# Residual rows of the third layer norm moved from an SBUF staging room to the first half of PSUM bank 0

A Trainium2 kernel in raw Bass, reviewed for correctness before it was run.

## The reference

~~~python
import numpy as np
import jax
import jax.numpy as jnp
def _softmax(x, axis=-1):
    return jax.nn.softmax(x, axis=axis)
def _gelu(x):
    return jax.nn.gelu(x, approximate=True)
def _silu(x):
    return jax.nn.silu(x)
def _sigmoid(x):
    return jax.nn.sigmoid(x)
def _layernorm(x, axis=-1, eps=1e-05):
    m = jnp.mean(x, axis=axis, keepdims=True)
    v = jnp.var(x, axis=axis, keepdims=True)
    return (x - m) / jnp.sqrt(v + eps)
def _scatter_add(tgt, idx, src, axis=0):
    return tgt.at[idx].add(src)
def _segment_sum(src, seg, n):
    return jax.ops.segment_sum(src, seg, n)
kernel_name = 'mk_seq_postln_d2_jaxref_r8_fa47ae'
def setup_inputs(seed: int=0):
    np.random.seed(seed)
    _w = jnp.asarray
    def _L0_attn_setup():
        import jax, jax.numpy as jnp
        import numpy as np
        B, L, H, I, K, G = (2, 512, 128, 256, 4, 8)
        EPS = 1e-05
        def _layernorm(x, g, b):
            m = x.mean(-1, keepdims=True)
            v = jnp.var(x, axis=-1, keepdims=True)
            return (x - m) * jax.lax.rsqrt(v + EPS) * g + b
        key = jax.random.key(seed)
        ks = jax.random.split(key, 8)
        s = 0.02
        return {'hidden_states': jax.random.normal(ks[0], (B, L, H), jnp.float32), 'in_proj_w': jax.random.normal(ks[1], (2 * I, H), jnp.float32) * s, 'conv_w': jax.random.normal(ks[2], (I, I // G, K), jnp.float32) * s, 'conv_b': jax.random.normal(ks[3], (I,), jnp.float32) * s, 'ln_g': jnp.ones((I,), jnp.float32), 'ln_b': jnp.zeros((I,), jnp.float32), 'fc_w': jax.random.normal(ks[4], (H, I), jnp.float32) * s, 'fc_b': jnp.zeros((H,), jnp.float32), 'cproj_w': jax.random.normal(ks[5], (I, H), jnp.float32) * s, 'cproj_b': jnp.zeros((I,), jnp.float32), 'out_w': jax.random.normal(ks[6], (H, I), jnp.float32) * s}
    _L0_attn_in = _L0_attn_setup()
    def _L0_ffn_setup():
        import jax, jax.numpy as jnp
        import numpy as np
        TOP_K = 2
        def _route(x2d, gate_w, num_experts, top_k):
            scores = jax.nn.softmax((x2d @ gate_w.T).astype(jnp.float32), axis=1)
            top_scores, sel = jax.lax.top_k(scores, top_k)
            sel_flat = sel.reshape(-1)
            counts = jnp.bincount(sel_flat, length=num_experts)
            order = jnp.argsort(sel_flat, stable=True)
            top_scores_sorted = top_scores.reshape(-1)[order]
            token_idx = order // top_k
            return (top_scores_sorted, token_idx, counts)
        def _grouped_swiglu(xr, w1, w2, w3, eid):
            out = jnp.zeros((xr.shape[0], w2.shape[-1]), dtype=xr.dtype)
            for e in range(w1.shape[0]):
                xe = jnp.where((eid == e)[:, None], xr, 0.0)
                h = jax.nn.silu(xe @ w1[e]) * (xe @ w3[e])
                out = out + h @ w2[e]
            return out
        key = jax.random.key(seed)
        ks = jax.random.split(key, 5)
        bs, slen, dim, hidden, E = (2, 256, 128, 352, 8)
        x = jax.random.normal(ks[0], (bs, slen, dim), dtype=jnp.float32)
        gate_w = jax.random.normal(ks[1], (E, dim), dtype=jnp.float32) * 0.02
        w1 = jax.random.normal(ks[2], (E, dim, hidden), dtype=jnp.float32) * 0.02
        w2 = jax.random.normal(ks[3], (E, hidden, dim), dtype=jnp.float32) * 0.02
        w3 = jax.random.normal(ks[4], (E, dim, hidden), dtype=jnp.float32) * 0.02
        return {'x': x, 'gate_w': gate_w, 'w1': w1, 'w2': w2, 'w3': w3}
    _L0_ffn_in = _L0_ffn_setup()
    def _L1_attn_setup():
        import jax, jax.numpy as jnp
        import numpy as np
        B, N, D = (4, 512, 128)
        H, M = (16, 32)
        DH = D // H
        def _feature_map(t, omega):
            t_omega = jnp.einsum('bhnd,dm->bhnm', t, omega)
            norm_sq = 0.5 * jnp.sum(t * t, axis=-1, keepdims=True)
            return jnp.exp(t_omega - norm_sq)
        key = jax.random.key(seed)
        ks = jax.random.split(key, 6)
        x = jax.random.normal(ks[0], (B, N, D), dtype=jnp.float32)
        Wqkv = jax.random.normal(ks[1], (D, 3 * D), dtype=jnp.float32) * 0.02
        bqkv = jnp.zeros((3 * D,), dtype=jnp.float32)
        Wout = jax.random.normal(ks[2], (D, D), dtype=jnp.float32) * 0.02
        bout = jnp.zeros((D,), dtype=jnp.float32)
        omega = jax.random.normal(ks[3], (DH, M), dtype=jnp.float32)
        return {'x': x, 'Wqkv': Wqkv, 'bqkv': bqkv, 'Wout': Wout, 'bout': bout, 'omega': omega}
    _L1_attn_in = _L1_attn_setup()
    def _L1_ffn_setup():
        import jax, jax.numpy as jnp
        import numpy as np
        D_IN, D_HID = (128, 512)
        def _ternary(key, shape):
            return jax.random.randint(key, shape, -1, 2).astype(jnp.float32)
        def _tlin(x, w, s):
            return jnp.einsum('bsi,oi->bso', x, w) * s
        key = jax.random.key(seed)
        ks = jax.random.split(key, 12)
        inv = lambda fan: 1.0 / np.sqrt(fan).astype(np.float32)
        return {'x': jax.random.normal(ks[0], (4, 256, D_IN), dtype=jnp.float32), 'w1_w': _ternary(ks[1], (D_HID, D_IN)), 'w1_s': jax.random.uniform(ks[2], (D_HID,), dtype=jnp.float32) * inv(D_IN), 'w2_w': _ternary(ks[3], (D_HID, D_IN)), 'w2_s': jax.random.uniform(ks[4], (D_HID,), dtype=jnp.float32) * inv(D_IN), 'h1_w': _ternary(ks[5], (D_HID, D_HID)), 'h1_s': jax.random.uniform(ks[6], (D_HID,), dtype=jnp.float32) * inv(D_HID), 'h2_w': _ternary(ks[7], (D_HID, D_HID)), 'h2_s': jax.random.uniform(ks[8], (D_HID,), dtype=jnp.float32) * inv(D_HID), 'w3_w': _ternary(ks[9], (D_IN, D_HID)), 'w3_s': jax.random.uniform(ks[10], (D_IN,), dtype=jnp.float32) * inv(D_HID)}
    _L1_ffn_in = _L1_ffn_setup()
    _d = {'L0_attn_hidden_states': _L0_attn_in['hidden_states'], 'L0_attn_in_proj_w': _L0_attn_in['in_proj_w'], 'L0_attn_conv_w': _L0_attn_in['conv_w'], 'L0_attn_conv_b': _L0_attn_in['conv_b'], 'L0_attn_ln_g': _L0_attn_in['ln_g'], 'L0_attn_ln_b': _L0_attn_in['ln_b'], 'L0_attn_fc_w': _L0_attn_in['fc_w'], 'L0_attn_fc_b': _L0_attn_in['fc_b'], 'L0_attn_cproj_w': _L0_attn_in['cproj_w'], 'L0_attn_cproj_b': _L0_attn_in['cproj_b'], 'L0_attn_out_w': _L0_attn_in['out_w'], 'L0_ffn_gate_w': _L0_ffn_in['gate_w'], 'L0_ffn_w1': _L0_ffn_in['w1'], 'L0_ffn_w2': _L0_ffn_in['w2'], 'L0_ffn_w3': _L0_ffn_in['w3'], 'L1_attn_Wqkv': _L1_attn_in['Wqkv'], 'L1_attn_bqkv': _L1_attn_in['bqkv'], 'L1_attn_Wout': _L1_attn_in['Wout'], 'L1_attn_bout': _L1_attn_in['bout'], 'L1_attn_omega': _L1_attn_in['omega'], 'L1_ffn_w1_w': _L1_ffn_in['w1_w'], 'L1_ffn_w1_s': _L1_ffn_in['w1_s'], 'L1_ffn_w2_w': _L1_ffn_in['w2_w'], 'L1_ffn_w2_s': _L1_ffn_in['w2_s'], 'L1_ffn_h1_w': _L1_ffn_in['h1_w'], 'L1_ffn_h1_s': _L1_ffn_in['h1_s'], 'L1_ffn_h2_w': _L1_ffn_in['h2_w'], 'L1_ffn_h2_s': _L1_ffn_in['h2_s'], 'L1_ffn_w3_w': _L1_ffn_in['w3_w'], 'L1_ffn_w3_s': _L1_ffn_in['w3_s']}
    _x0 = _d['L0_attn_hidden_states']
    _d['L0_attn_hidden_states'] = jax.random.normal(jax.random.fold_in(jax.random.key(seed), 1), (8, 256, 128), dtype=_x0.dtype)
    del _x0
    return _d
def reference(L0_attn_hidden_states, L0_attn_in_proj_w, L0_attn_conv_w, L0_attn_conv_b, L0_attn_ln_g, L0_attn_ln_b, L0_attn_fc_w, L0_attn_fc_b, L0_attn_cproj_w, L0_attn_cproj_b, L0_attn_out_w, L0_ffn_gate_w, L0_ffn_w1, L0_ffn_w2, L0_ffn_w3, L1_attn_Wqkv, L1_attn_bqkv, L1_attn_Wout, L1_attn_bout, L1_attn_omega, L1_ffn_w1_w, L1_ffn_w1_s, L1_ffn_w2_w, L1_ffn_w2_s, L1_ffn_h1_w, L1_ffn_h1_s, L1_ffn_h2_w, L1_ffn_h2_s, L1_ffn_w3_w, L1_ffn_w3_s):
    def _L0_attn_ref(hidden_states, in_proj_w, conv_w, conv_b, ln_g, ln_b, fc_w, fc_b, cproj_w, cproj_b, out_w):
        import jax, jax.numpy as jnp
        import numpy as np
        B, L, H, I, K, G = (2, 512, 128, 256, 4, 8)
        EPS = 1e-05
        def _layernorm(x, g, b):
            m = x.mean(-1, keepdims=True)
            v = jnp.var(x, axis=-1, keepdims=True)
            return (x - m) * jax.lax.rsqrt(v + EPS) * g + b
        p = hidden_states @ in_proj_w.T
        h, gate = (p[..., :I], p[..., I:])
        gate = jax.nn.silu(gate)
        hc = jnp.transpose(h, (0, 2, 1))
        conv = jax.lax.conv_general_dilated(hc, conv_w, window_strides=(1,), padding=[(K - 1, 0)], feature_group_count=G, dimension_numbers=('NCH', 'OIH', 'NCH'))
        conv = conv + conv_b[None, :, None]
        h = jnp.transpose(conv, (0, 2, 1)) * gate
        residual = h
        hn = _layernorm(h, ln_g, ln_b)
        m = jax.nn.silu(hn @ fc_w.T + fc_b) @ cproj_w.T + cproj_b
        h = m + residual
        return h @ out_w.T
    def _L0_ffn_ref(x, gate_w, w1, w2, w3):
        import jax, jax.numpy as jnp
        import numpy as np
        TOP_K = 2
        def _route(x2d, gate_w, num_experts, top_k):
            scores = jax.nn.softmax((x2d @ gate_w.T).astype(jnp.float32), axis=1)
            top_scores, sel = jax.lax.top_k(scores, top_k)
            sel_flat = sel.reshape(-1)
            counts = jnp.bincount(sel_flat, length=num_experts)
            order = jnp.argsort(sel_flat, stable=True)
            top_scores_sorted = top_scores.reshape(-1)[order]
            token_idx = order // top_k
            return (top_scores_sorted, token_idx, counts)
        def _grouped_swiglu(xr, w1, w2, w3, eid):
            out = jnp.zeros((xr.shape[0], w2.shape[-1]), dtype=xr.dtype)
            for e in range(w1.shape[0]):
                xe = jnp.where((eid == e)[:, None], xr, 0.0)
                h = jax.nn.silu(xe @ w1[e]) * (xe @ w3[e])
                out = out + h @ w2[e]
            return out
        bs, slen, dim = x.shape
        E, top_k = (gate_w.shape[0], TOP_K)
        x2d = x.reshape(bs * slen, dim)
        top_scores, token_idx, counts = _route(x2d, gate_w, E, top_k)
        routed_in = (x2d[token_idx].astype(jnp.float32) * top_scores[:, None]).astype(x.dtype)
        Tr = bs * slen * top_k
        eid = jnp.repeat(jnp.arange(E), counts, total_repeat_length=Tr)
        routed_out = _grouped_swiglu(routed_in, w1, w2, w3, eid)
        out = jnp.zeros((bs * slen, dim), dtype=x.dtype).at[token_idx].add(routed_out)
        return out.reshape(bs, slen, dim)
    def _L1_attn_ref(x, Wqkv, bqkv, Wout, bout, omega):
        import jax, jax.numpy as jnp
        import numpy as np
        B, N, D = (4, 512, 128)
        H, M = (16, 32)
        DH = D // H
        def _feature_map(t, omega):
            t_omega = jnp.einsum('bhnd,dm->bhnm', t, omega)
            norm_sq = 0.5 * jnp.sum(t * t, axis=-1, keepdims=True)
            return jnp.exp(t_omega - norm_sq)
        b, n, d = x.shape
        qkv = x @ Wqkv + bqkv
        q, k, v = jnp.split(qkv, 3, axis=-1)
        def to_heads(t):
            return t.reshape(b, n, H, DH).transpose(0, 2, 1, 3)
        q, k, v = (to_heads(q), to_heads(k), to_heads(v))
        q_prime = _feature_map(q, omega)
        k_prime = _feature_map(k, omega)
        k_sum = jnp.sum(k_prime, axis=2)
        denominator = jnp.einsum('bhnm,bhm->bhn', q_prime, k_sum)[..., None]
        k_v = jnp.einsum('bhnm,bhnd->bhmd', k_prime, v)
        numerator = jnp.einsum('bhnm,bhmd->bhnd', q_prime, k_v)
        out = numerator / (denominator + 1e-06)
        out = out.transpose(0, 2, 1, 3).reshape(b, n, d)
        return out @ Wout + bout
    def _L1_ffn_ref(x, w1_w, w1_s, w2_w, w2_s, h1_w, h1_s, h2_w, h2_s, w3_w, w3_s):
        import jax, jax.numpy as jnp
        import numpy as np
        D_IN, D_HID = (128, 512)
        def _ternary(key, shape):
            return jax.random.randint(key, shape, -1, 2).astype(jnp.float32)
        def _tlin(x, w, s):
            return jnp.einsum('bsi,oi->bso', x, w) * s
        h = jax.nn.silu(_tlin(x, w1_w, w1_s)) * _tlin(x, w2_w, w2_s)
        h = jax.nn.gelu(_tlin(h, h1_w, h1_s), approximate=False)
        h = jax.nn.gelu(_tlin(h, h2_w, h2_s), approximate=False)
        return _tlin(h, w3_w, w3_s)
    x = L0_attn_hidden_states
    x = _layernorm(x + _L0_attn_ref(x, L0_attn_in_proj_w, L0_attn_conv_w, L0_attn_conv_b, L0_attn_ln_g, L0_attn_ln_b, L0_attn_fc_w, L0_attn_fc_b, L0_attn_cproj_w, L0_attn_cproj_b, L0_attn_out_w), axis=-1)
    x = _layernorm(x + _L0_ffn_ref(x, L0_ffn_gate_w, L0_ffn_w1, L0_ffn_w2, L0_ffn_w3), axis=-1)
    x = _layernorm(x + _L1_attn_ref(x, L1_attn_Wqkv, L1_attn_bqkv, L1_attn_Wout, L1_attn_bout, L1_attn_omega), axis=-1)
    x = _layernorm(x + _L1_ffn_ref(x, L1_ffn_w1_w, L1_ffn_w1_s, L1_ffn_w2_w, L1_ffn_w2_s, L1_ffn_h1_w, L1_ffn_h1_s, L1_ffn_h2_w, L1_ffn_h2_s, L1_ffn_w3_w, L1_ffn_w3_s), axis=-1)
    return x
_drawn_inputs = setup_inputs
def setup_inputs(seed=0):
    import zlib
    import numpy as np
    out = dict(_drawn_inputs(seed))
    spreads = {'L0_attn_ln_g': (1.0, 0.2),
     'L0_attn_ln_b': (0.0, 0.1),
     'L0_attn_fc_b': (0.0, 0.1),
     'L0_attn_cproj_b': (0.0, 0.1),
     'L1_attn_bqkv': (0.0, 0.1),
     'L1_attn_bout': (0.0, 0.1)}
    factors = {}
    for name, (base, spread) in spreads.items():
        noise = np.random.default_rng([zlib.crc32(name.encode()), seed]).standard_normal(out[name].shape)
        drawn = base * np.exp(spread * noise) if base else spread * noise
        out[name] = jnp.asarray(drawn.astype(out[name].dtype))
    for name, factor in factors.items():
        out[name] = (out[name] * factor).astype(out[name].dtype)
    return out
~~~

## The kernel before

This version passed the check below.

Parts that the change does not touch are left out, as marked.

~~~python
import numpy as np
import concourse.bass as bass
from concourse import mybir
from contextlib import ExitStack
P = 128
BATCHES, SEQ, D = 8, 256, 128
TOKENS = BATCHES * SEQ
TILES = SEQ // P
INNER, TAPS, GROUPS = 256, 4, 8
PAD = TAPS - 1
EXPERTS, TOP_K, HIDDEN = 8, 2, 352
HIDDEN_TILES = -(-HIDDEN // P)
SLOT_TILES = TOKENS * TOP_K // P + EXPERTS - 1
DUMMY_TILES = EXPERTS - 1
FULL_AFTER = ((4, 9), (6, 6))
AHEAD = sum(n for _, n in FULL_AFTER)
PHASE_ENDS = [b for b, _ in FULL_AFTER] + [TOKENS // 256]
PHASE_TILES = [n for _, n in FULL_AFTER] + [SLOT_TILES - AHEAD]
PHASE_FIRST = [sum(PHASE_TILES[:k]) for k in range(len(PHASE_TILES))]
PHASES = len(PHASE_TILES)
STEP_K = TILES * TOP_K
WIDE = D + 2
AT_SCORE, AT_DEST = D, D + 1
ANSWERS = TOKENS * TOP_K + (EXPERTS + DUMMY_TILES) * P
RING = 11
EARLY_BATCHES = 4
FIRST_TILES = TOKENS // BATCHES * EARLY_BATCHES * TOP_K // P + EXPERTS - 1 - FULL_AFTER[0][1]
FIRST_END = AHEAD + FIRST_TILES
REGION = TOKENS + P
ROWS = EXPERTS * REGION + DUMMY_TILES * P
HEADS, FEATS = 16, 32
HEAD_DIM = D // HEADS
GROUP_HEADS = P // FEATS
HEAD_GROUPS = HEADS // GROUP_HEADS
FF = 512
FF_TILES = FF // P
ATTENTION_STEPS, MLP_LAG = 12, 3
EARLY = 2
FLY = 3
EPS = 1e-5
ROUTE_BANK = (6, 6, 6, 6, 6, 6, 6, 7)
AT_RANK = SEQ + 32
AT_COUNT = AT_RANK + TILES * EXPERTS
TABLE_STEPS = 16
SPLIT_AT = (15, 17, 19, 21, 27, 29, 31, 33)
EXPERTS_AT = {0: (0, 1), 1: (2, 3), 2: (4, 5), 3: (6,), 4: (7,)}
LOW_FIRST = {2: 2, 3: 4, 4: 6, 5: 7}
LOW_LAST = {1: (0, 1), 2: (3,), 3: (5,)}
C_IDENT, C_BEFORE, C_KVMASK = 0, P, 2 * P
C_IOTA = C_KVMASK + 2 * FEATS
C_BASE = C_IOTA + EXPERTS
C_UPTO = C_BASE + EXPERTS
C_TILE = C_UPTO + EXPERTS * EXPERTS
C_ROW = C_TILE + SLOT_TILES
MEMSETS = 5
C_TINY = C_ROW + SLOT_TILES
C_DEST = C_TINY + 1
C_SPLIT = C_DEST + BATCHES * TILES * TOP_K
C_ALL = C_SPLIT + 3
# ... lines 60 to 76 left out
def build(nc, A, out):
    fp32, f32r, bf16 = mybir.dt.float32, mybir.dt.float32r, mybir.dt.bfloat16
    u32, i32 = mybir.dt.uint32, mybir.dt.int32
    ALU, ACT, AX = mybir.AluOpType, mybir.ActivationFunctionType, mybir.AxisListType
    ctx = ExitStack()
    with ctx:
        def sb(name, shape, dt=fp32):
            return ctx.enter_context(nc.sbuf_tensor("sb_" + name, shape, dt))
        def sems(prefix, names):
            return {n: ctx.enter_context(nc.semaphore(f"{prefix}_{n}")) for n in names.split()}
        routed = nc.dram_tensor("routed", [ROWS, WIDE], fp32).ap()
        answers = nc.dram_tensor("answers", [ANSWERS, D], fp32).ap()
# ... lines 89 to 154 left out
        res_of, stats_of, mv_of, rstd_of = (res, work[:, 2, SEQ:]), (stats, stats_odd), (mv, mv_odd), (rstd, rstd_odd)
        stats_h = sb("stats_h", [P, TILES, 6])
        mv_h = sb("mv_h", [P, TILES, 2])
        veps_h = sb("veps_h", [P, TILES])
        rstd_hs = sb("rstd_hs", [P, 2, TILES])
        rstd_h = rstd_hs[:, 0, :]
        top = sb("top", [P, TILES, EXPERTS])
        top_at = sb("top_at", [P, TILES, EXPERTS], u32)
# ... lines 163 to 181 left out
        upto_2 = sb("upto_2", [P, 1 + 2 * EXPERTS])
        region_2 = sb("region_2", [P, 2 * EXPERTS])
        step_2 = sb("step_2", [P, 2 * EXPERTS])
        expert_i = sb("expert_i", [P, max(PHASE_TILES)], i32)
        region_step = sb("region_step", [P, EXPERTS])
        first_rows = sb("first_rows", [P, max(PHASE_TILES)])
        skip_rows = sb("skip_rows", [P, EXPERTS])
        past, past_rows = (work[:, 3, n * SEQ:n * SEQ + max(PHASE_TILES[:-1]) * EXPERTS].rearrange("p (t e) -> p t e", e=EXPERTS) for n in range(2))
        past_2, past_rows_2 = (work[:, n, 0:PHASE_TILES[-1] * 2 * EXPERTS].rearrange("p (t r) -> p t r", r=2 * EXPERTS) for n in (3, 1))
        ends = sb("ends", [P, EXPERTS], i32)
        expert_f = sb("expert_f", [P, max(PHASE_TILES)])
        start_f = sb("start_f", [P, max(PHASE_TILES)])
        expert_t = sb("expert_t", [P, SLOT_TILES], i32)
        start_t = sb("start_t", [P, SLOT_TILES], i32)
        rooms = (FLY * HIDDEN_TILES * P, FLY * HIDDEN_TILES * P, FLY * HIDDEN, RING * WIDE, TILES * D, FF_TILES * D)
        starts = [sum(rooms[:n]) for n in range(len(rooms) + 1)]
        stage = sb("stage", [P, max(EXPERTS * 2 * HIDDEN, starts[-1])])
        w13 = stage[:, 0:EXPERTS * 2 * HIDDEN].rearrange("p (e c) -> p e c", e=EXPERTS)
        hid_room, hidT_room, act1_room, rows_in, f_res, ff_out = (stage[:, a:b] for a, b in zip(starts, starts[1:]))
        rows_in = rows_in.rearrange("p (j d) -> p j d", d=WIDE)
        ff_out = ff_out.rearrange("p (j d) -> p j d", d=D)
        rT_hi, rT_lo = sb("rT_hi", [P, FLY, P], f32r), sb("rT_lo", [P, FLY, P], f32r)
        rows_ahead = xT_in[:, :, :].rearrange("p b t -> p (b t)")[:, 0:AHEAD * WIDE].rearrange("p (j d) -> p j d", d=WIDE)
        def routed_row(t):
            return rows_ahead[:, t, :] if t < AHEAD else rows_in[:, (t - AHEAD) % RING, :]
        hid, hidT = (r.rearrange("p (j f) -> p j f", j=FLY) for r in (hid_room, hidT_room))
        act1 = act1_room[:, 0:FLY * HIDDEN].rearrange("p (j f) -> p j f", j=FLY)
        got_last = w2[:, :, :, :].rearrange("p e h d -> p (e h d)").rearrange("p (n t k d) -> p n t k d", t=TILES, k=TOP_K, d=D)
        def got(b):
            return got_first[:, b, :, :, :] if b < EARLY_BATCHES else got_last[:, b - EARLY_BATCHES, :, :, :]
        x_kept = rows_by_k[:, :, :, 0, 0:D]
        kvT = hT[:, 0, 1, :].rearrange("p (g c) -> p g c", c=2 * FEATS)
        sum1 = work[:, 0, 0:SEQ].rearrange("p (t d) -> p t d", d=D)
        res2_of = (res, work[:, 0, SEQ:])
        v_rooms = room(xT_in)[:, :, SEQ:].rearrange("p (n t) (g c) -> p n t g c", t=TILES, c=2 * FEATS)
        x2T = work[:, 1, SEQ:]
        rden, att = work[:, 2, SEQ:], work[:, 3, 0:SEQ]
        x2_hi, x2_lo = ([w[:, n, 0:SEQ] for n in range(2)] for w in (xT_hi, xT_lo))
        st = room(x_in)[:, :, 0:SEQ]
        kp = hidT_room[:, 0:TILES * HEADS * FEATS].rearrange("p (t f) -> p t f", t=TILES)
        qp = act1_room[:, 0:HEAD_GROUPS * SEQ].rearrange("p (g t) -> p g t", t=SEQ)
        def over(parts, first, n, k):
            return parts[:, :, :].rearrange("p e c -> p (e c)")[:, first:first + n * k].rearrange("p (n k) -> p n k", k=k)
        x3T_hi, x3T_lo = (over(w, 0, BATCHES, SEQ) for w in (w13_hi, w13_lo))
        a_hi, a_lo = (over(w, TOKENS, FF_TILES, SEQ) for w in (w13_hi, w13_lo))
        g_hi, g_lo = (over(w, TOKENS + FF_TILES * SEQ, FF_TILES, SEQ) for w in (w13_hi, w13_lo))
        def g_rooms(b):
            return (x3T_hi[:, 0:FF_TILES, :], x3T_lo[:, 0:FF_TILES, :]) if isinstance(b, int) and b == BATCHES - 1 else (g_hi, g_lo)
        st_hi, st_lo = (over(w, TOKENS + 2 * FF_TILES * SEQ, 4, SEQ) for w in (w13_hi, w13_lo))
        fi_hi, fi_lo = (over(w, 0, 2, FF) for w in (front_hi, front_lo))
        f_silu = work[:, 0:2, :].rearrange("p n (m t) -> p (n m) t", t=SEQ)
        f_a, f_g = room(x_in)[:, :, 0:SEQ], room(x_in)[:, :, SEQ:]
        f_last = room(xT_in)[:, :, 0:SEQ]
        f_out = work[:, 2, 0:TILES * D]
        odd = sb("odd", [P, 2 * FF_TILES + 1])
        odd_any = sb("odd_any", [P, 2 * FF_TILES + 1])
        odd_i = sb("odd_i", [FEATS, 1], i32)
        ps = ctx.enter_context(nc.psum_tensor("ps", [P, 8, 512], fp32))
        in_bank, opening_bank = (1, 2, 3, 1), (1, 2, 6, 7)
        front_ps = (ps[:, 0:2, :], ps[:, 2:4, :])
        def first_bank(i, m):
            return opening_bank[m] if isinstance(i, int) and i == 0 else in_bank[m]
        def half_bank(bank, m):
            return ps[:, bank + m % 2, m // 2 * SEQ:(m // 2 + 1) * SEQ]
        def second_bank(b, m):
            return ps[:, 4 + (m + 2) % 4, 0:SEQ] if isinstance(b, int) and b == 0 else half_bank(4, m)
        ld = sems("ld", "const bias front x_first x conv w13_a w13_b w2 att ff ff_h0 ff_h1")
        wt = sems("wt", "before memset hid_zero conv_mm front_hi front_lo fc_g conv_b3 cproj_bb small_mm small out_b3 zero_rows moe_hi moe_lo att_hi att_lo ff_hi ff_lo fi_hi fi_lo ff_out odd_any odd_mm odd_i")
        g0 = sems("g0", "x_hi x_lo front gate h mv rstd pre tr pre_tr hT fc mid out res"
                  " mv1 rstd1 x1 kept x1_tr x1T logits choice below exps weigh score"
                  " rank_mm added place row carry sent_0 sent_1 sent_2")
        sent_of = [g0[f"sent_{k}"] for k in range(PHASES)]
        carrier = sems("carrier", "dve pool")
        tb = sems("tb", "ends step ready rest")
        mo = sems("mo", "tr hi lo up act1 hid hid_tr hidT down out stored_ahead")
        mo_out = [ctx.enter_context(nc.semaphore(f"mo_stored{j}")) for j in range(FLY)]
        mo_in = [ctx.enter_context(nc.semaphore(f"mo_loaded{j}")) for j in range(FLY)]
        at_got = [ctx.enter_context(nc.semaphore(f"at_got{b}")) for b in range(BATCHES)]
        at = sems("at", "ones sum1 res mv rstd x2 tr x2T lo qk st st_hi st_lo v_mm v_tok"
                  " kf kp qf qp kv_mm kv nd rden att out bout3 tiny3"
                  " res3 mv3 rstd3 x3 tr3 x3_hi x3_lo")
        ff = sems("ff", "in_mm silu act a_hi a_lo g1 g_hi g_lo g2 h1_mm h2_mm out_mm res mv rstd out stored")
        block = ctx.enter_context(nc.Block())
        def loaded(engine, table, first, count, most):
            return nc.values_load_multi_w_load_instructions(table[0:1, bass.ds(first, count)], engines=(engine,),
                                                            min_val=0, max_val=most, skip_runtime_bounds_check_because="the table is built within these bounds")[1]
        @block.sync
        def _(sp):
            for tile, src in ((w_h, "w_h"), (conv_bd, "conv_bd")):
                sp.dma_start(tile[:, :, :], A[src]).then_inc(ld["front"], 16)
            sp.dma_start(xT_in[:, 0, :], A["xT"][:, 0, :]).then_inc(ld["x_first"], 16)
            for tile, src in ((fc_wT, "fc_wT"), (cproj, "cproj"), (out_wT, "out_wT")):
                sp.dma_start(tile[:, :, :], A[src]).then_inc(ld["conv"], 16)
            sp.dma_start(xT_in[:, 1:, :], A["xT"][:, 1:, :]).then_inc(ld["x"], 16)
            sp.dma_start(x_in[:, :, :], A["x_tok"]).then_inc(ld["x"], 16)
            for half, sem in enumerate((ld["w13_a"], ld["w13_b"])):
                part = slice(half * EXPERTS // 2, (half + 1) * EXPERTS // 2)
                sp.dma_start(w13[:, part, :], A["w13"][:, part, :]).then_inc(sem, 16)
            sp.dma_start(w2[:, :, :, :], A["w2"]).then_inc(ld["w2"], 16)
            sp.dma_start(routed[EXPERTS * REGION:ROWS, :], A["pad"][EXPERTS * P:, :]).then_inc(wt["zero_rows"], 16)
            for tile, src in ((qk_w, "qk_w"), (omega, "omega")):
                sp.dma_start(tile[:, :, :], A[src]).then_inc(ld["att"], 16)
            for tile, src in ((qk_b, "qk_b"), (wv, "wv"), (bv, "bv"), (wout, "wout"), (bout, "bout")):
                sp.dma_start(tile[:, :], A[src]).then_inc(ld["att"], 16)
            sp.dma_start(ff_s[:, :, :], A["ff_s"]).then_inc(ld["ff"], 16)
            sp.dma_start(ff_out_s[:, :], A["ff_out_s"]).then_inc(ld["ff"], 16)
            sp.wait_ge(wt["conv_mm"], 2)
            sp.dma_start(ff_in[:, :, :], A["ff_in"]).then_inc(ld["ff"], 16)
            def load_rows(first, count):
                start = loaded(mybir.EngineType.SP, start_t, first, count, ROWS - P)
                for k in range(count):
                    t = first + k
                    wait(sp, mo["tr"], t - FLY + 1)
                    if t >= AHEAD:
                        v = t - AHEAD
                        wait(sp, mo_out[(v - RING) % FLY], 16 * ((v - RING) // FLY + 1))
                    sp.dma_start(routed_row(t), routed[bass.ds(start[k], P), :]).then_inc(mo_in[t % FLY], 16)
            def pads(first, count):
                end = loaded(mybir.EngineType.SP, ends, first, count, EXPERTS * REGION)
                for k in range(count):
                    e = first + k
# ... lines 303 to 348 left out
        def _(pool):
# ... lines 350 to 354 left out
            def inverse_root(sem_mv, sem, n, mv_, veps_, rstd_, tiles):
                pool.wait_ge(sem_mv, 2 * n)
                wait(pool, sem, 2 * n - 2)
                nc.gpsimd.tensor_tensor(veps_[:, 0:tiles], mv_[:, 0:tiles, 1], eps[:, 0:tiles], ALU.add).then_inc(sem, 1)
                pool.wait_ge(sem, 2 * n - 1)
                for t in range(0, tiles, TILES):
# ... lines 361 to 373 left out
            def norm_root(b):
                if live(b, BATCHES):
                    wait(pool, g0["pre"], b - 1)
                    inverse_root(g0["mv"], g0["rstd"], b + 1, mv_h, veps_h, rstd_hs[:, b % 2, :], TILES)
            def first_root(b):
                if live(b, BATCHES):
# ... lines 380 to 459 left out
            def answers_sum(b):
                if live(b, BATCHES):
                    pool.wait_ge(at_got[b], 16)
                    wait(pool, at["res"], b)
                    nc.gpsimd.tensor_tensor(sum1[:, :, :], got(b)[:, :, 0, :], got(b)[:, :, 1, :], ALU.add).then_inc(at["sum1"], 1)
            def low_x2(b):
                if live(b, BATCHES):
# ... lines 467 to 478 left out
            def x3_root(b):
                if live(b, BATCHES):
                    inverse_root(at["mv3"], at["rstd3"], b + 1, mv_h, veps_h, rstd_h, TILES)
            def attention_step(s):
                answers_sum(s)
# ... lines 484 to 758 left out
        def _(dve):
            V = nc.vector
            def by_tile(rows):
                return rows.rearrange("p (t d) -> p t d", d=D)
            def split(hi, lo, src, sem_hi, sem_lo, n):
# ... lines 764 to 770 left out
            def row_moments(stats_, mv_, tiles, sem, n):
# ... lines 772 to 775 left out
                last.then_inc(sem, 1)
            def moments(src, stats_, mv_, tiles, width, sem, n):
                row_sums(src, stats_, tiles, width, sem)
                row_moments(stats_, mv_, tiles, sem, n)
            def normalise(dst, src, mv_, rstd_, tiles, width, sem):
# ... lines 781 to 784 left out
                last.then_inc(sem, 1)
            def normalise_rows(b, src, mv_, rstd_, sem):
                for t in range(TILES):
                    last = V.scalar_tensor_tensor(x_kept[:, b, t, :], src[:, t * D:(t + 1) * D], mv_[:, t, 0:1],
                                                  rstd_[:, t:t + 1].to_broadcast([P, D]), ALU.subtract, ALU.mult)
                last.then_inc(sem, 1)
# ... lines 791 to 832 left out
            def small_weights():
                dve.wait_ge(wt["small_mm"], 4)
                V.scalar_tensor_tensor(fc_g[:, :, :], ps[:, 2, 0:D].unsqueeze(1).to_broadcast([P, 2, D]), -1.0 / INNER, fc_g[:, :, :],
                                       ALU.mult, ALU.add).then_inc(wt["fc_g"], 1)
                V.tensor_copy(mid_out[:, :], ps[:, 4, 0:D]).then_inc(wt["small"], 1)
                V.tensor_tensor(fc_bias[:, :], ps[:, 6, 0:1], fc_b[:, :], ALU.add).then_inc(wt["small"], 1)
                split3(out_b3[:, :], ps[:, 5, 0:D], out_bias, b_part[:, 0:D], b_rest[:, 0:D], wt["out_b3"])
            iota = const[:, C_IOTA:C_IOTA + EXPERTS]
# ... lines 841 to 864 left out
            def mark_both(b):
                dve.wait_ge(g0["choice"], 4 * b + 3)
                wait(dve, g0["rank_mm"], b)
                V.tensor_tensor(either[:, :, :], by_choice[:, :, 0, :], by_choice[:, :, 1, :], ALU.add).then_inc(g0["choice"], 1)
            def add_first(b):
                dve.wait_ge(g0["choice"], 4 * b + 4)
                wait(dve, g0["carry"], b)
                V.tensor_tensor(earlier[:, 1, :], earlier[:, 0, :], either[:, 0, :], ALU.add).then_inc(g0["added"], 1)
            count_ps = [ps[:, n, AT_COUNT:AT_COUNT + EXPERTS] for n in ROUTE_BANK]
            def read_counts(b):
                phase = PHASE_ENDS.index(b + 1)
                if phase == 0:
                    dve.wait_ge(wt["before"], 10)
                    V.tensor_scalar(need_i[:, :], count_ps[b], float(P - 1), None, ALU.add).then_inc(tb["rest"], 1)
                else:
                    dve.wait_ge(tb["step"], TABLE_STEPS * phase)
                if b == BATCHES - 1:
                    V.tensor_tensor(ends[:, :], count_ps[b], base, ALU.add).then_inc(tb["ends"], 1)
                V.tensor_scalar(n_tiles_i[:, :], count_ps[b], float(P - 1) if b == BATCHES - 1 else 0.0, None, ALU.add).then_inc(tb["step"], 1)
            tri = const[:, C_UPTO:C_UPTO + EXPERTS * EXPERTS].rearrange("p (a b) -> p a b", b=EXPERTS)
            def share_tiles(phase):
# ... lines 886 to 898 left out
            def list_tiles(phase):
# ... lines 900 to 902 left out
                V.tensor_tensor(past[:, 0:n, :], upto[:, 1:].unsqueeze(1).to_broadcast([P, n, EXPERTS]),
                                const[:, C_TILE:C_TILE + n].unsqueeze(2).to_broadcast([P, n, EXPERTS]), ALU.is_le).then_inc(tb["step"], 1)
                V.scalar_tensor_tensor(skip_rows[:, :], share[:, :], -float(P), region_step[:, :], ALU.mult, ALU.add).then_inc(tb["step"], 1)
                dve.wait_ge(tb["step"], at + 2)
                V.tensor_tensor(past_rows[:, 0:n, :], past[:, 0:n, :], skip_rows[:, :].unsqueeze(1).to_broadcast([P, n, EXPERTS]),
# ... lines 908 to 913 left out
                dve.wait_ge(tb["step"], at + 5)
                V.tensor_tensor(start_t[:, mine], start_f[:, 0:n], first_rows[:, 0:n], ALU.add).then_inc(tb["ready"], 1)
                V.tensor_tensor(taken[:, 0:EXPERTS], taken[:, 0:EXPERTS], share[:, :], ALU.add).then_inc(tb["step"], 1)
                dve.wait_ge(tb["step"], at + 6)
                V.tensor_tensor(region_step[:, :], taken[:, 1:EXPERTS + 1], taken[:, 0:EXPERTS], ALU.subtract).then_inc(tb["step"], 1)
                dve.wait_ge(tb["ready"], phase + 1)
                V.tensor_scalar(first_rows[:, :], const[:, C_TILE:C_TILE + max(PHASE_TILES)], taken[:, 0:1], float(P), ALU.add,
                                ALU.mult).then_inc(tb["step"], 1)
                dve.wait_ge(tb["step"], at + 7)
                V.tensor_scalar(region_step[:, :], region_step[:, :], float(P), float(REGION), ALU.mult, ALU.add).then_inc(tb["step"], 1)
            def first_shares():
                dve.wait_ge(tb["rest"], 1)
# ... lines 926 to 931 left out
                dve.wait_ge(tb["rest"], 4)
                V.tensor_tensor(taken[:, EXPERTS:2 * EXPERTS], taken[:, 0:EXPERTS], first_share[:, :], ALU.add).then_inc(tb["rest"], 1)
            def first_steps():
                dve.wait_ge(tb["rest"], 5)
# ... lines 936 to 941 left out
                dve.wait_ge(tb["rest"], 9)
                V.scalar_tensor_tensor(step_2[:, :], step_2[:, :], float(P), region_2[:, :], ALU.mult, ALU.add).then_inc(tb["rest"], 1)
            def share_rest():
                at = TABLE_STEPS * (PHASES - 1)
# ... lines 946 to 951 left out
                V.tensor_tensor(upto_p[:, :, :], tri, share[:, :].unsqueeze(1).to_broadcast([P, EXPERTS, EXPERTS]), ALU.mult).then_inc(tb["step"], 1)
                V.scalar_tensor_tensor(step_2[:, EXPERTS:], share[:, :], -float(P), step_2[:, EXPERTS:], ALU.mult, ALU.add).then_inc(tb["step"], 1)
                dve.wait_ge(tb["step"], at + 4)
                V.reduce_sum(upto_2[:, EXPERTS + 1:], upto_p[:, :, :], axis=AX.X).then_inc(tb["step"], 1)
                dve.wait_ge(tb["step"], at + 6)
                V.tensor_scalar(upto_2[:, EXPERTS + 1:], upto_2[:, EXPERTS + 1:], upto_2[:, EXPERTS:EXPERTS + 1], None, ALU.add).then_inc(tb["step"], 1)
            def list_rest():
                at, n, regions = TABLE_STEPS * (PHASES - 1) + 7, PHASE_TILES[-1], 2 * EXPERTS
# ... lines 960 to 972 left out
                V.tensor_scalar(expert_t[:, mine], expert_i[:, 0:n], EXPERTS - 1, None, ALU.bitwise_and)
                V.tensor_tensor(start_t[:, mine], start_f[:, 0:n], first_rows[:, 0:n], ALU.add).then_inc(tb["ready"], 1)
            def place(b):
                dve.wait_ge(g0["rank_mm"], b + 1)
                if b + 1 in PHASE_ENDS:
                    read_counts(b)
                V.tensor_tensor(rank_of[:, :, :].rearrange("p (t k) e -> p t k e", k=TOP_K), by_choice,
                                rank_ps[b].unsqueeze(2).to_broadcast([P, TILES, TOP_K, EXPERTS]),
                                ALU.mult).then_inc(g0["place"], 1)
                V.tensor_tensor(earlier[:, 0, :], earlier[:, 1, :], either[:, 1, :], ALU.add).then_inc(g0["carry"], 1)
                dve.wait_ge(g0["place"], b + 1)
                with nc.allow_low_precision(reason="one term of the sum is a whole number, the rest are zero"):
# ... lines 985 to 993 left out
            def weigh_and_place(b):
# ... lines 995 to 1003 left out
                V.reciprocal(rdenom[:, :], denom[:, :]).then_inc(g0["weigh"], 1)
                V.tensor_tensor(earlier[:, 0, :], earlier[:, 1, :], either[:, 1, :], ALU.add).then_inc(g0["carry"], 1)
                dve.wait_ge(g0["place"], b + 1)
                with nc.allow_low_precision(reason="one term of the sum is a whole number, the rest are zero"):
# ... lines 1008 to 1033 left out
            def residual(b):
                dve.wait_ge(g0["out"], b + 1)
                wait(dve, g0["x1"], b - 1)
                if b == 0:
                    dve.wait_ge(ld["x"], 32)
                V.tensor_tensor(res_of[b % 2][:, 0:SEQ], ps[:, 7, 0:SEQ], x_in[:, b, :], ALU.add).then_inc(g0["res"], 1)
                dve.wait_ge(g0["res"], b + 1)
                row_sums(res_of[b % 2], stats_of[b % 2], TILES, D, g0["mv1"])
                row_moments(stats_of[b % 2], mv_of[b % 2], TILES, g0["mv1"], b + 1)
            def first_norm(b):
                dve.wait_ge(g0["rstd1"], 2 * (b + 1))
                for t in range(TILES):
                    last = V.tensor_scalar(x_kept[:, b, t, :], res_of[b % 2][:, t * D:(t + 1) * D], mv_of[b % 2][:, t, 0:1],
                                           rstd_of[b % 2][:, t:t + 1], ALU.subtract, ALU.mult)
                last.then_inc(g0["x1"], 1)
# ... lines 1049 to 1057 left out
            def gate_and_moments(b):
                gated(b)
                dve.wait_ge(g0["h"], b + 1)
                row_sums(h_flat, stats_h, TILES, INNER, g0["mv"])
                wait(dve, g0["rstd"], 2 * b)
                row_moments(stats_h, mv_h, TILES, g0["mv"], b + 1)
            def conv_step(i):
                if live(i - 3, BATCHES):
# ... lines 1066 to 1165 left out
            def odd_weights():
                dve.wait_ge(wt["odd_any"], 2 * FF_TILES + 1)
                V.tensor_scalar(odd_any[:, :], odd[:, :], 0.0, None, ALU.not_equal).then_inc(wt["odd_any"], 1)
            def odd_count():
                dve.wait_ge(wt["odd_mm"], 1)
                V.tensor_reduce(odd_i[:, :], ps[0:FEATS, 0, 0:2 * FF_TILES + 1], axis=AX.X, op=ALU.max).then_inc(wt["odd_i"], 1)
            def high_parts(b, part):
                if live(b, BATCHES):
                    dve.wait_ge(at["st"], 2 * b + part + 1)
                    wait(dve, at["qf"] if part else at["kf"], b)
                    if b == 0:
                        dve.wait_ge(mo["up"], SLOT_TILES)
                    n = slice(0, 2) if part else slice(2, 4)
                    V.tensor_copy(st_hi[:, n, :], st[:, n, :]).then_inc(at["st_hi"], 1)
            def x2_residual(b):
                if live(b, BATCHES):
                    dve.wait_ge(at["sum1"], b + 1)
                    wait(dve, at["x2"], b - 1)
                    V.tensor_tensor(by_tile(res2_of[b % 2][:, :]), sum1[:, :, :], x_kept[:, b, :, :], ALU.add).then_inc(at["res"], 1)
            def x2_moments(b):
                if live(b, BATCHES):
                    dve.wait_ge(at["res"], b + 1)
                    moments(res2_of[b % 2], stats_of[b % 2], mv_of[b % 2], TILES, D, at["mv"], b + 1)
            def x2_norm(b):
                if live(b, BATCHES):
                    dve.wait_ge(at["rstd"], 2 * b + 2)
                    normalise_rows(b, res2_of[b % 2], mv_of[b % 2], rstd_of[b % 2], at["x2"])
            def biased_v(b):
                if live(b, BATCHES):
                    if b == 0:
                        dve.wait_ge(at["ones"], 2)
                    dve.wait_ge(at["v_mm"], b + 1)
                    wait(dve, at["kv_mm"], b - 1)
                    by_group = "p (t g c) -> p t g c"
                    for t in range(TILES):
                        last = V.tensor_tensor(v_rooms[:, b % 2, t, :, 0:FEATS],
                                               ps[:, 2, t * D:(t + 1) * D].rearrange("p (g c) -> p g c", c=FEATS),
                                               bv[:, :].rearrange("p (g c) -> p g c", c=FEATS), ALU.add)
                    last.then_inc(at["v_tok"], 1)
            def own_sums(b):
                if live(b, BATCHES):
                    dve.wait_ge(at["kv_mm"], b + 1)
                    wait(dve, at["nd"], b)
                    V.tensor_tensor(kvT[:, :, :], ps[:, 1, 0:2 * P].rearrange("p (g c) -> p g c", c=2 * FEATS),
                                    const[:, C_KVMASK:C_IOTA].unsqueeze(1).to_broadcast([P, HEAD_GROUPS, 2 * FEATS]), ALU.mult).then_inc(at["kv"], 1)
            def inverse_sums(b):
                if live(b, BATCHES):
                    dve.wait_ge(at["nd"], b + 1)
                    wait(dve, at["att"], b)
                    V.reciprocal(rden, ps[:, 3, SEQ:]).then_inc(at["rden"], 1)
            def attended(b):
                if live(b, BATCHES):
                    dve.wait_ge(at["rden"], b + 1)
                    wait(dve, at["out"], b)
                    V.tensor_tensor(att, ps[:, 3, 0:SEQ], rden, ALU.mult).then_inc(at["att"], 1)
            def x3_residual(b):
                if live(b, BATCHES):
                    dve.wait_ge(at["out"], b + 1)
                    dve.wait_ge(at["x2"], b + 1)
                    wait(dve, at["x3"], b)
                    V.tensor_tensor(by_tile(f_res), by_tile(ps[:, 3, 0:SEQ]), x_kept[:, b, :, :], ALU.add).then_inc(at["res3"], 1)
            def x3_moments(b):
                if live(b, BATCHES):
                    dve.wait_ge(at["res3"], b + 1)
                    moments(f_res, stats_h, mv_h, TILES, D, at["mv3"], b + 1)
            def x3_norm(b):
                if live(b, BATCHES):
                    dve.wait_ge(at["rstd3"], 2 * b + 2)
                    normalise_rows(b, f_res, mv_h, rstd_h, at["x3"])
            def low_x3(b):
                if live(b, BATCHES):
                    dve.wait_ge(at["x3_hi"], b + 1)
                    V.tensor_tensor(x3T_lo[:, b, :], ps[:, 0, SEQ:], x3T_hi[:, b, :].bitcast(fp32), ALU.subtract).then_inc(at["x3_lo"], 1)
            def attention_step(s):
                x3_residual(s - 6)
                high_parts(s - 4, 1)
                x3_moments(s - 6)
                low_x3(s - 7)
                x2_residual(s)
                inverse_sums(s - 5)
                high_parts(s - 3, 0)
                attended(s - 5)
                x3_norm(s - 6)
                x2_moments(s)
                x2_norm(s - 1)
                biased_v(s - 3)
                own_sums(s - 4)
            def mlp_first(i, tiles=range(FF_TILES)):
                for m in tiles:
                    if live(i, BATCHES):
                        n = FF_TILES * i + m
                        dve.wait_ge(ff["silu"], n + 1)
                        wait(dve, ff["a_lo"], FF_TILES * i if isinstance(i, int) and i == 2 else n - FF_TILES + 1)
                        V.scalar_tensor_tensor(f_a[:, m, :], ps[:, first_bank(i, m), SEQ:], ff_s[:, 1, m:m + 1],
                                               f_silu[:, m, :], ALU.mult, ALU.mult).then_inc(ff["act"], 1)
            def shared_low_parts(b):
                for m in range(FF_TILES // 2, FF_TILES):
                    dve.wait_ge(ff["a_hi"], FF_TILES * b + m + 1)
                    V.tensor_tensor(a_lo[:, m, :], f_a[:, m, :], a_hi[:, m, :].bitcast(fp32), ALU.subtract).then_inc(ff["a_lo"], 1)
            def mlp_rest(i):
                b = i - 3
                if live(b, BATCHES):
                    dve.wait_ge(ff["out_mm"], b + 1)
                    wait(dve, ff["out"], b)
                    out_rows = ps[:, 0:TILES, 0:D] if isinstance(b, int) and b == BATCHES - 1 else by_tile(ps[:, 0, 0:TILES * D])
                    V.tensor_tensor(by_tile(f_res), out_rows, x_kept[:, b, :, :], ALU.add).then_inc(ff["res"], 1)
                    dve.wait_ge(ff["res"], b + 1)
                    moments(f_res, stats, mv, TILES, D, ff["mv"], b + 1)
                    dve.wait_ge(ff["rstd"], 2 * b + 2)
                    wait(dve, ff["stored"], 16 * b)
                    normalise(f_out, f_res, mv, rstd, TILES, D, ff["out"])
                low_parts_of_second(i - 1)
                high_parts_of_first(i)
                if isinstance(i, int) and i == BATCHES - 1:
                    shared_low_parts(i)
            def low_parts_of_second(b, tiles=range(FF_TILES)):
                for m in tiles:
                    if live(b, BATCHES):
                        n = FF_TILES * b + m
                        dve.wait_ge(ff["g1"], n + 1)
                        if not isinstance(b, int) or b < BATCHES - 1:
                            wait(dve, ff["h2_mm"], FF_TILES * b)
                        hi, lo = g_rooms(b)
                        split(hi[:, m, :], lo[:, m, :], f_g[:, m, :], ff["g_hi"], ff["g_lo"], n + 1)
            def parts_of_first(i):
                for m in range(FF_TILES):
                    dve.wait_ge(ff["act"], FF_TILES * i + m + 1)
                    split(a_hi[:, m, :], a_lo[:, m, :], f_a[:, m, :], ff["a_hi"], ff["a_lo"], FF_TILES * i + m + 1)
            def high_parts_of_first(i, tiles=range(FF_TILES)):
# ... lines 1295 to 1353 left out
        def _(pe):
# ... lines 1355 to 1440 left out
            def x1_transposes(b):
# ... lines 1442 to 1444 left out
                for t in range(TILES):
                    last = transpose(ps[:, ROUTE_BANK[b], t * P:(t + 1) * P], x_kept[:, b, t, :], ident)
                last.then_inc(g0["x1_tr"], 1)
            def projection(b):
# ... lines 1449 to 1570 left out
            def x2_transposes(b):
                if live(b, BATCHES):
# ... lines 1573 to 1578 left out
                    for t in range(TILES):
                        last = transpose(ps[:, 6, t * P:(t + 1) * P], x_kept[:, b, t, :], ident)
                    last.then_inc(at["tr"], 1)
            def values(b):
# ... lines 1583 to 1630 left out
            def query_products(b):
                if live(b, BATCHES):
# ... lines 1633 to 1635 left out
                    pe.wait_ge(at["qp"], b + 1)
                    wait(pe, at["res3"], b)
                    for a in range(2):
                        if a:
# ... lines 1640 to 1654 left out
            def x3_transposes(b):
                if live(b, BATCHES):
                    pe.wait_ge(at["x3"], b + 1)
                    wait(pe, at["x3_lo"], b)
                    if b == 0:
                        pe.wait_ge(wt["odd_i"], 1)
                    for t in range(TILES):
                        last = transpose(ps[:, 0, SEQ + t * P:SEQ + (t + 1) * P], x_kept[:, b, t, :], ident)
                    last.then_inc(at["tr3"], 1)
            def attention_step(s):
# ... lines 1665 to 1781 left out
            def mlp(exact):
# ... lines 1783 to 1786 left out
                x3_transposes(6)
                pe.wait_ge(at["res3"], BATCHES)
                first_layer(1, (2,), exact)
                pe.wait_ge(ff["act"], FF_TILES)
# ... lines 1791 to 1815 left out
def layouts(a):
# ... lines 1817 to 1820 left out
    A = {}
# ... lines 1822 to 1888 left out
def kernel(**inputs):
# ... lines 1890 to 1894 left out
    for name, a in laid.items():
        arrays[f"in_{name}"] = a
        A[name] = nc.dram_tensor(f"in_{name}", a.shape, mybir.dt.from_np(a.dtype), kind="ExternalInput").ap()
    out = nc.dram_tensor("out", [TOKENS, D], mybir.dt.float32, kind="ExternalOutput").ap()
# ... lines 1899 to 1902 left out
~~~

## The change

The sum of attention output and kept rows, from which the third layer norm is taken, is now built in `x3_rows = ps[:, 0, 0:SEQ]` instead of the SBUF room `f_res`. VectorE writes it in `x3_residual`, takes its moments in `x3_moments` and normalises it into `x_kept` in `x3_norm`. The transposes of the same stage use only the second half of bank 0, so the first half is taken as room. With one input of the normalisation in PSUM, that instruction no longer has two SBUF tensor inputs and should contend less with GpSimd.

~~~diff
--- before.py
+++ after.py
@@ -238,8 +238,9 @@
         odd_i = sb("odd_i", [FEATS, 1], i32)
         ps = ctx.enter_context(nc.psum_tensor("ps", [P, 8, 512], fp32))
         in_bank, opening_bank = (1, 2, 3, 1), (1, 2, 6, 7)
         front_ps = (ps[:, 0:2, :], ps[:, 2:4, :])
+        x3_rows = ps[:, 0, 0:SEQ]
         def first_bank(i, m):
             return opening_bank[m] if isinstance(i, int) and i == 0 else in_bank[m]
         def half_bank(bank, m):
             return ps[:, bank + m % 2, m // 2 * SEQ:(m // 2 + 1) * SEQ]
@@ -1222,17 +1223,17 @@
                 if live(b, BATCHES):
                     dve.wait_ge(at["out"], b + 1)
                     dve.wait_ge(at["x2"], b + 1)
                     wait(dve, at["x3"], b)
-                    V.tensor_tensor(by_tile(f_res), by_tile(ps[:, 3, 0:SEQ]), x_kept[:, b, :, :], ALU.add).then_inc(at["res3"], 1)
+                    V.tensor_tensor(by_tile(x3_rows), by_tile(ps[:, 3, 0:SEQ]), x_kept[:, b, :, :], ALU.add).then_inc(at["res3"], 1)
             def x3_moments(b):
                 if live(b, BATCHES):
                     dve.wait_ge(at["res3"], b + 1)
-                    moments(f_res, stats_h, mv_h, TILES, D, at["mv3"], b + 1)
+                    moments(x3_rows, stats_h, mv_h, TILES, D, at["mv3"], b + 1)
             def x3_norm(b):
                 if live(b, BATCHES):
                     dve.wait_ge(at["rstd3"], 2 * b + 2)
-                    normalise_rows(b, f_res, mv_h, rstd_h, at["x3"])
+                    normalise_rows(b, x3_rows, mv_h, rstd_h, at["x3"])
             def low_x3(b):
                 if live(b, BATCHES):
                     dve.wait_ge(at["x3_hi"], b + 1)
                     V.tensor_tensor(x3T_lo[:, b, :], ps[:, 0, SEQ:], x3T_hi[:, b, :].bitcast(fp32), ALU.subtract).then_inc(at["x3_lo"], 1)
~~~

## The check

The check is the build for the chip, then a run in the instruction-level simulator with its race detector on. The run must end, and the outputs must be finite and agree with the reference within bounds. The ways it can end:

A. it passes
B. a data race: two accesses to the same memory (SBUF, PSUM or DRAM) that nothing orders, a PSUM bank conflict among them
C. a semaphore race: a wait that different increments can meet, or an increment or clear that is not ordered with a wait and can change what the wait sees
D. deadlock or hang: instructions wait on each other for ever, whether the build finds the cycle, the simulator stops, or the run times out
E. NaN or inf turns up in an output or on the way
F. wrong values: finite, but they differ from the reference by more than the check allows
G. a read of memory that was never written or still holds another tile's data, or an access out of bounds
H. the build refuses the kernel: no space, an operand or instruction that the hardware rules do not allow, or a check of the builder such as low-precision accumulation
I. the chip stops the program with an error

## The review, before the run

**Operands and layout.** `x3_rows` is [128, 256] fp32, the first 1 KiB of bank 0. `by_tile(x3_rows)` has the same form as the existing `by_tile(ps[:, 3, 0:SEQ])`. Each changed instruction keeps at most one PSUM tensor input: `x3_residual` reads bank 3 and SBUF, and `normalise_rows` reads `x3_rows` with SBUF scalars and a broadcast. The fp32 write to PSUM by VectorE is legal. Nothing here should be refused.

**Values.** The write, the statistics and the normalisation are all on VectorE, in order and through `res3`, `mv3`, `rstd3` and `x3`. A transpose into columns 256..511 can clear written-bits over the bank but leaves data in columns 0..255. The numbers should not change.

**Semaphore counts.** No increment or wait is added or removed. `res3`, `x3` and `mv3` reach the same totals, so no new deadlock or semaphore race comes from the edit.

**Reuse of columns 0..255.** `odd_count` reads `ps[0:FEATS, 0, 0:2 * FF_TILES + 1]`, on VectorE. The product that fills it is on TensorE and must precede `x3_residual(0)`; its place is not shown. Later, `mlp_rest` reads the MLP output from the same columns. That output for batch 0 probably comes after `x3_norm(7)`. Both are plausible but not fully visible.

**Bank 0 shared between engines: the least trusted place.** Before the change, bank 0 in this stage held only the transposed rows in its second half. TensorE wrote them, another engine made the high part, and VectorE read them in `low_x3`. These were chained by `tr3`, `x3_hi` and `x3_lo`. The high part is absent from VectorE's `attention_step` and GpSimd has no PSUM access, so ScalarE must read it. VectorE now makes three further kinds of access to that bank.

The Trainium skill's PSUM page says that two engines must not touch one bank and 32-partition quadrant at once, even at disjoint columns. The existing code respects this. `x3_transposes(0)` waits for `wt["odd_i"]`, although `odd_count` reads columns 0..8 and the transposes write from column 256.

Trace batches 6 and 7:

- `x3_norm(6)` raises `x3` to 7.
- TensorE's `x3_transposes(6)` waits for `x3` >= 7 and `x3_lo` >= 6, then writes `ps[:, 0, SEQ + t * P:...]`.
- VectorE's `x3_residual(7)` waits for `out` >= 8, `x2` >= 8 and `x3` >= 7, then writes `ps[:, 0, 0:SEQ]`.

`out` >= 8 could order the two only if TensorE issued the output product of batch 7 after `x3_transposes(6)`. In `mlp` the line after `x3_transposes(6)` is `pe.wait_ge(at["res3"], BATCHES)`. That wait needs `x3_residual(7)`, which needs `out` at 8. The product therefore stands before the transposes in TensorE's stream, or the passing kernel would have hung. So `out` says nothing about these transposes, and both accesses can start from the same increment of `x3`.

In VectorE's stream almost nothing separates `x3_norm(6)` from `x3_residual(7)` but `mlp_first(0, (0, 1))`, because `x2_moments(12)`, `x2_norm(11)`, `biased_v(9)` and `own_sums(8)` are not live.

The ScalarE read has the same gap for every batch from 1. In the step order, `x3_residual(b)` and `x3_moments(b)` come before `low_x3(b - 1)`, and only `low_x3` waits for `x3_hi` >= b. VectorE can write and read bank 0 while ScalarE still reads batch b - 1 there. `attended(b)` precedes `x3_norm(b - 1)`, so `out` for b does not appear to depend on that ScalarE read either.

With `f_res` in SBUF none of this mattered. The move would need `x3_residual(b)` to wait for `x3_hi` >= b, which also covers the transposes through `tr3`. `x3_lo` would serve if `low_x3` were moved ahead of it.

**Same-batch order.** `x3_transposes(b)` waits for `x3` >= b + 1, so it does follow `x3_norm(b)`. Only the next batch's rows are unprotected.

Chances: A 9, B 83, C 1, D 1, E 1, F 2, G 1, H 1, I 1.

Forecast: B

## The result

The version failed with a data race.

~~~text
PsumBankConflict: PSUM bank conflict (core 0): DVE WRITE(ps) and the earlier PE WRITE(ps) both use PSUM bank 0, partitions 0-31, and nothing orders them: the earlier instruction is PE instruction #1098 and engine DVE is only synchronized with PE instructions through #1096. Two engines may not access one 2048-byte PSUM bank within the same 32-partition quadrant at the same time, reads included and whether or not their bytes overlap (here partitions 0-127 on PE and 0-127 on DVE): the bank is one single-ported RAM per partition and the hardware does not arbitrate. On trn2 the NEFF runs to completion and NRT reports TRAINIUM_NC_ERROR_TYPE_PSUM_COLLISION (NRT_EXEC_COMPLETED_WITH_ERR, code 1004), a colliding read can return corrupted data and a colliding Activation or DVE write is mostly dropped; measured for every pairing of a PE write, an Activation read or write and a DVE read or write in one block, clean across quadrants and across banks. Order the two with a semaphore wait, or put them on different banks. (neuron-cc's scheduler fences such pairs, in a pass concourse does not run; Tile serializes the accesses to each PSUM bank.)
Prior Instruction I-7197 :  PE Matmult out=[dt.float32@ps_set+384:[[4096, 128], [1, 128]]] in=[dt.float32@sb_const_set:[[514, 128], [1, 128]], dt.float32@sb_rows_of_set+260:[[4160, 128], [1, 128]]] start_tensor_calc=True stop_tensor_calc=True is_transpose=True tile_size=(128, 128) tile_position=(0, 0)  update:S[at_tr3]++1
Current Instruction I-3410 : DVE TensorTensor wait:S[at_x3]>=1 out=[dt.float32@ps_set:[[4096, 128], [1, 256]]] in=[dt.float32@ps_set+1536:[[4096, 128], [1, 256]], dt.float32@sb_rows_of_set+520:[[4160, 128], [260, 2], [1, 128]]] op=AluOpType.add  update:S[at_res3]++1
~~~

## The repair

A later version passed the same check. Against the failing version:

~~~diff
--- before.py
+++ after.py
@@ -233,19 +233,20 @@
         f_a, f_g = room(x_in)[:, :, 0:SEQ], room(x_in)[:, :, SEQ:]
         f_last = room(xT_in)[:, :, 0:SEQ]
         f_out = work[:, 2, 0:TILES * D]
         odd = sb("odd", [P, 2 * FF_TILES + 1])
         odd_any = sb("odd_any", [P, 2 * FF_TILES + 1])
         odd_i = sb("odd_i", [FEATS, 1], i32)
         ps = ctx.enter_context(nc.psum_tensor("ps", [P, 8, 512], fp32))
         in_bank, opening_bank = (1, 2, 3, 1), (1, 2, 6, 7)
         front_ps = (ps[:, 0:2, :], ps[:, 2:4, :])
-        x3_rows = ps[:, 0, 0:SEQ]
+        def x3_rows(b):
+            return ps[:, 0, 0:SEQ] if b < BATCHES - 1 else f_res
         def first_bank(i, m):
             return opening_bank[m] if isinstance(i, int) and i == 0 else in_bank[m]
         def half_bank(bank, m):
             return ps[:, bank + m % 2, m // 2 * SEQ:(m // 2 + 1) * SEQ]
         def second_bank(b, m):
             return ps[:, 4 + (m + 2) % 4, 0:SEQ] if isinstance(b, int) and b == 0 else half_bank(4, m)
         ld = sems("ld", "const bias front x_first x conv w13_a w13_b w2 att ff ff_h0 ff_h1")
         wt = sems("wt", "before memset hid_zero conv_mm front_hi front_lo fc_g conv_b3 cproj_bb small_mm small out_b3 zero_rows moe_hi moe_lo att_hi att_lo ff_hi ff_lo fi_hi fi_lo ff_out odd_any odd_mm odd_i")
         g0 = sems("g0", "x_hi x_lo front gate h mv rstd pre tr pre_tr hT fc mid out res"
@@ -1218,27 +1219,29 @@
                 if live(b, BATCHES):
                     dve.wait_ge(at["rden"], b + 1)
                     wait(dve, at["out"], b)
                     V.tensor_tensor(att, ps[:, 3, 0:SEQ], rden, ALU.mult).then_inc(at["att"], 1)
             def x3_residual(b):
                 if live(b, BATCHES):
                     dve.wait_ge(at["out"], b + 1)
                     dve.wait_ge(at["x2"], b + 1)
                     wait(dve, at["x3"], b)
-                    V.tensor_tensor(by_tile(x3_rows), by_tile(ps[:, 3, 0:SEQ]), x_kept[:, b, :, :], ALU.add).then_inc(at["res3"], 1)
+                    if b < BATCHES - 1:
+                        wait(dve, at["x3_hi"], b)
+                    V.tensor_tensor(by_tile(x3_rows(b)), by_tile(ps[:, 3, 0:SEQ]), x_kept[:, b, :, :], ALU.add).then_inc(at["res3"], 1)
             def x3_moments(b):
                 if live(b, BATCHES):
                     dve.wait_ge(at["res3"], b + 1)
-                    moments(x3_rows, stats_h, mv_h, TILES, D, at["mv3"], b + 1)
+                    moments(x3_rows(b), stats_h, mv_h, TILES, D, at["mv3"], b + 1)
             def x3_norm(b):
                 if live(b, BATCHES):
                     dve.wait_ge(at["rstd3"], 2 * b + 2)
-                    normalise_rows(b, x3_rows, mv_h, rstd_h, at["x3"])
+                    normalise_rows(b, x3_rows(b), mv_h, rstd_h, at["x3"])
             def low_x3(b):
                 if live(b, BATCHES):
                     dve.wait_ge(at["x3_hi"], b + 1)
                     V.tensor_tensor(x3T_lo[:, b, :], ps[:, 0, SEQ:], x3T_hi[:, b, :].bitcast(fp32), ALU.subtract).then_inc(at["x3_lo"], 1)
             def attention_step(s):
                 x3_residual(s - 6)
                 high_parts(s - 4, 1)
                 x3_moments(s - 6)
                 low_x3(s - 7)
~~~

## Why

**The two instructions.** The earlier one is a TensorE transpose that updates `S[at_tr3]`, so it comes from `x3_transposes`. Its output `ps_set+384` is column 384 of bank 0, which is `SEQ + t * P` with t = 1. Its input is `sb_rows_of_set+260`. A partition row holds 4160 elements = 8 batches × 2 tiles × 2 choices × 130, so a batch is 520 and a tile is 260. Offset 260 is batch 0, tile 1, which makes this `x3_transposes(0)`.

The later one is a VectorE add that updates `S[at_res3]`, reads `ps_set+1536` (bank 3, column 0) and `sb_rows_of_set+520` (batch 1), and waits for `S[at_x3]>=1`. That is `x3_residual(1)`. Its output `ps_set` with 256 columns is the new `x3_rows = ps[:, 0, 0:SEQ]`.

**Why nothing orders them.** `x3_norm(0)` raises `x3` to 1. That increment lets TensorE start `x3_transposes(0)` through `pe.wait_ge(at["x3"], b + 1)`. It also satisfies `wait(dve, at["x3"], b)` in `x3_residual(1)`, which is VectorE waiting on its own earlier work.

The remaining waits there are `out` >= 2 and `x2` >= 2. The tool says VectorE is synchronized with TensorE only through #1096, and the transpose is #1098, so no wait met so far reaches it. In step 7, `low_x3(0)` does wait for `x3_hi`, but it stands after `x3_residual(1)` and `x3_moments(1)`.

The columns are disjoint (0..255 against 384..511), but the rule is per bank and quadrant. With `f_res` in SBUF the same lack of order was harmless, which is why the version before passed.

**The repair.** The curing line for batches 1 to 6 is `wait(dve, at["x3_hi"], b)` in `x3_residual`. `x3_hi` rises once per batch, since `low_x3(b)` waits for b + 1, so the value b means that the high parts of batches 0 to b - 1 are made. They are made from the transposes. In the passing kernel `low_x3` read the transposed columns behind `x3_hi` alone, so this semaphore does carry the order from TensorE. The wait also covers the engine that reads bank 0 to make the high part, a second gap that the tool did not reach.

After that wait, no transpose enters the bank until `x3_transposes(b)`, which needs `x3` >= b + 1 and so follows `x3_norm(b)`. `x3_moments` and `x3_norm` need no wait of their own.

For batch 7, `x3_rows(b)` returns `f_res`, so VectorE stays out of bank 0's first half in this stage and needs no order with `x3_transposes(6)`. The changes at the three call sites only carry that choice. This is a cure: a true order for batches 1 to 6 and a separate memory for batch 7. Batch 0 has no earlier `x3_transposes` to wait for.

**Not settled.** Which instruction #1096 is cannot be counted out. Why batch 7 went back to SBUF is not shown. No run that keeps it in PSUM behind the same wait is shown.

## On a chip

It can do harm on trn2. The Trainium skill's page "PSUM — Partial Sum Buffer" measures overlapping TensorE and VectorE accesses in one bank and quadrant as a `PSUM_COLLISION` with status 1004, even at disjoint columns, and says that a colliding VectorE write is mostly dropped, which would spoil the residual rows. Whether these two instructions overlap in time on a given run is not shown.

## The review in hindsight

The forecast was right. The deciding step was to look at who else uses bank 0 rather than which columns, and then to see that one increment of `x3` releases both `x3_transposes(b - 1)` and `x3_residual(b)`. It also proposed the wait that the repair uses, `x3_hi` >= b.

The worked pair was not the one reported. It traced batches 6 and 7, because a line of `mlp` fixed the place of the output product there, while the tool stopped at batches 0 and 1.

One supporting remark does not carry over: "almost nothing separates `x3_norm(6)` from `x3_residual(7)`". Between `x3_norm(0)` in step 6 and `x3_residual(1)` in step 7 stand `x2_moments(6)`, `x2_norm(5)`, `biased_v(3)` and `own_sums(2)`, all live, and the last two wait for TensorE (`v_mm` >= 4, `kv_mm` >= 3). The tool shows that none of these waits reached the transpose, but the review did not check them for an early pair.

## What to carry to other kernels

When a buffer moves from SBUF into a free part of a PSUM bank, list every engine that touches any column of that bank in the same 32-partition quadrant, and find the wait that orders each pair. Waits that were enough for the SBUF buffer need not cover the new neighbours.
Look for one increment that releases both the neighbour's access to this batch and the next batch's first write. A later semaphore in the neighbour's chain, waited for before that first write, can order several engines at once.
